# A change to a kernel

A Trainium2 kernel in raw Bass. Each change is traced through the code before it is run; then its result is given, and at the end why.

## The inputs

From the reference program:

~~~python
kernel_name = 'mk_gnn_ffn_d1_gnn_r32_7790d2'
~~~

The reference program's inputs, by name, type and shape:

~~~text
x: float32 [3125, 256]
src: int32 [50000]
dst: int32 [50000]
edge_attr_4: float32 [50000, 4]
edge_attr_8: float32 [50000, 8]
node_vec1: float32 [3125, 1]
L0_gnn_W_sc0: float32 [64, 64]
L0_gnn_W_sc1: float32 [64, 64]
L0_gnn_W_lin1_0: float32 [64, 64]
L0_gnn_W_lin1_1: float32 [64, 64]
L0_gnn_fc_w0: float32 [8, 64]
L0_gnn_fc_w1: float32 [64, 256]
L0_gnn_W_lin2_0: float32 [128, 64]
L0_gnn_W_lin2_1: float32 [128, 64]
L0_ffn_Wr: float32 [256, 8]
L0_ffn_W1s: float32 [256, 1024]
L0_ffn_b1s: float32 [1024]
L0_ffn_W2s: float32 [1024, 256]
L0_ffn_b2s: float32 [256]
L0_ffn_W1p: float32 [8, 256, 1024]
L0_ffn_b1p: float32 [8, 1024]
L0_ffn_W2p: float32 [8, 1024, 256]
L0_ffn_b2p: float32 [8, 256]
~~~

## The kernel

This version passes the check below. Parts that the changes do not touch are left out, as marked.

~~~python
from contextlib import ExitStack
import numpy as np
import concourse.bass as bass
from concourse import mybir
ALU = mybir.AluOpType
ACT = mybir.ActivationFunctionType
F32 = mybir.dt.float32
F32R = mybir.dt.float32r
I32 = mybir.dt.int32
AX_X = mybir.AxisListType.X
P = 128
NODES, FEAT, EDGES = 3125, 256, 50000
MUL, NB, RN, NUM_NEIGH = 64, 8, 64, 16.0
HID, EXPERTS = 1024, 8
EPS = 1e-5
NT = -(-NODES // P)
NPAD = NT * P
GROUP = 5
# ... lines 19 to 24 left out
SPAN = 64
BLOCKS = NPAD // SPAN
ITER = 8
PAIR = 2
TOK = 256
SUB = TOK // P
LEAST = 3
TILES = 2 * NPAD // TOK + 2 + LEAST * (EXPERTS - 2)
# ... lines 33 to 35 left out
KC = FEAT // P
FC = HID // P
# ... lines 38 to 46 left out
def at(i, n=1):
    return bass.ds(i, n)
def gnn_moe_kernel(nc, x, src_t, dst_t, dst_w, sh_t, ele_t, z_t, w_sc0, w_sc1, w_l0, w_l1, fc0, fc1, w_20, w_21,
# ... lines 50 to 56 left out
    xT_d = dram("xT_d", (2, P, KC, NPAD))
    base_d = dram("base_d", (NPAD, FEAT))
    slots_d = dram("slots_d", (SLOTS, 2), I32)
    with ExitStack() as whole:
        def keep(name, shape, dt=F32):
            return whole.enter_context(nc.sbuf_tensor(name, shape, dt))
        ident = keep("ident", [P, P])
        ones = keep("ones", [P, P])
        earlier = keep("earlier", [P, P])
        iota_row = keep("iota_row", [P, P])
        counts_i = keep("counts_i", [1, 2 * EXPERTS + 1], I32)
        pos_i = keep("pos_i", [P, NT, 2], I32)
        meta_i = keep("meta_i", [P, NT, 2, 2], I32)
        logits = keep("logits", [P, NT, EXPERTS])
        raw = keep("x_raw", [P, WW])
        whi0 = keep("x_whi0", [P, WW], F32R)
        wlo0 = keep("x_wlo0", [P, WW], F32R)
# ... lines 74 to 80 stand in the diff
            y_sb = gkeep("y_sb", [P, BLOCKS + 2, FEAT])
            zo = gkeep("zo", [P, NT])
            with ExitStack() as edges:
                def ekeep(name, shape, dt=F32):
                    return edges.enter_context(nc.sbuf_tensor(name, shape, dt))
                rounds_i = ekeep("rounds_i", [1, 1], I32)
                first_node = ekeep("first_node", [P, T])
                block_f = ekeep("block_f", [P, T])
                mask = ekeep("mask", [P, 2, T])
                residue = ekeep("residue", [P, T, C])
                src_sb = ekeep("src_sb", [P, T, C], I32)
# ... lines 92 to 98 left out
                u_w_in, x_end_in, base_out = (edges.enter_context(nc.semaphore(n)) for n in (
                    "u_w_in", "u_x_end_in", "base_out"))
                h_out = [edges.enter_context(nc.semaphore(f"h_out{i}")) for i in range(2)]
# ... lines 102 to 106 left out
    def link(ins):
        done[0] += 1
        ins.then_inc(sem, 1)
        eng.wait_ge(sem, done[0])
    return link
def node_block(nc, v):
    x, z_t, dst_w = v["x"], v["z_t"], v["dst_w"]
    zo, sh_all, base_d, raw = v["zo"], v["sh_all"], v["base_d"], v["raw"]
    ident, ones, earlier, iota_row = v["ident"], v["ones"], v["earlier"], v["iota_row"]
    h_tab, span_d = v["h_tab"], v["span_d"]
# ... lines 117 to 122 stand in the diff
            return ctx.enter_context(nc.sbuf_tensor(name, shape, dt))
        def pb(name):
            return ctx.enter_context(nc.psum_tensor(name, [P, 512], F32))
        def sem(name):
            return ctx.enter_context(nc.semaphore(name))
        s_sb = sb("s_sb", [P, NT, FEAT])
        x_sb = sb("x_sb", [P, NT, FEAT])
        z_sb = sb("z_sb", [P, NT])
        zi = sb("zi", [P, NT])
        zs = sb("zs", [P, NT])
# ... lines 133 to 153 left out
        rounds = sb("rounds", [P, 1])
# ... lines 155 to 160 left out
        offset = sb("offset", [P, T])
        residue_i = sb("residue_i", [P, T, C], I32)
        psT = [pb(f"node_psT{i}") for i in range(2)]
        psH = [pb(f"node_psH{i}") for i in range(2)]
        z_in, w_in, dst_in, tab_in = sem("z_in"), sem("nw_in"), sem("dst_in"), sem("tab_in")
        fc_in = sem("fc_in")
        x_in = [sem(f"x_in{g}") for g in range(NG)]
        span_out, span_in = sem("span_out"), sem("span_in")
        h_out, base_out = v["h_out"], v["base_out"]
        w_mix, u_w_in, mix_zero = v["w_mix"], v["u_w_in"], sem("mix_zero")
# ... lines 171 to 177 stand in the diff
        xn_ready, turned, xT_ready = sem("xn_ready"), sem("turned"), sem("xT_ready")
        mixed, h_ready, s_ready = sem("mixed"), sem("h_ready"), sem("s_ready")
        block = ctx.enter_context(nc.Block())
        @block.sync
        def _(sp):
            sp.dma_start(z_sb[:], z_t).then_inc(z_in, 16)
            for g in range(NG):
                if g == 1:
                    sp.dma_start(dst_i[:], dst_w).then_inc(dst_in, 16)
                    sp.wait_ge(x_in[0], 16)
                    sp.sem_inc(x_ready, 1)
                    sp.wait_ge(w_in, 16 * 8)
                sp.dma_start(x_sb[:, GROUP * g:GROUP * (g + 1), :],
                             x.rearrange("(t p) f -> p t f", p=P)[:, GROUP * g:GROUP * (g + 1), :]
                             ).then_inc(x_in[g], 16)
            for dst, src in ((src_sb, v["src_t"]), (dst_ti, v["dst_t"])):
                sp.dma_start(dst[:].rearrange("p t c -> p (t c)"), src).then_inc(tab_in, 16)
            sp.dma_start(sh_all[:].rearrange("p t c n -> p (t c n)"), v["sh_t"]).then_inc(tab_in, 16)
            for n, column in enumerate((1, 0, 3, 2)):
                sp.dma_start(fc_w[:, n, :], v["fc1"][:, MUL * column:MUL * (column + 1)]).then_inc(fc_in, 16)
            sp.wait_ge(fczero, 1)
            sp.wait_ge(pool_step, 2)
# ... lines 200 to 205 stand in the diff
                sp.wait_ge(x_in[g], 16)
                sp.sem_inc(x_ready, 1)
            sp.wait_ge(span_out, 16)
            sp.dma_start(span_all[:], span_d.rearrange("t (o c) -> o t c", o=1).to_broadcast([P, T, 2])
                         ).then_inc(span_in, 16)
            top, bottom = slice(0, MUL), slice(MUL, P)
            w_a, w_d = v["w_20"][0:MUL, :], v["w_20"][MUL:2 * MUL, :]
            w_b, w_c = v["w_21"][0:MUL, :], v["w_21"][MUL:2 * MUL, :]
            sp.wait_ge(mix_zero, 1)
            for part, half, side, cols, block_w in ((top, 0, 0, top, w_c), (bottom, 0, 0, bottom, w_c),
                                                    (top, 0, 1, top, w_b), (bottom, 0, 1, bottom, w_b),
                                                    (top, 1, 0, bottom, w_c), (bottom, 1, 0, top, w_a),
                                                    (top, 1, 1, bottom, w_b), (bottom, 1, 1, top, w_d)):
                sp.dma_start(w_mix[part, half, side, cols], block_w).then_inc(u_w_in, 16)
            sp.dma_start(v["wr"][:], v["w_r"].rearrange("(k p) e -> p k e", p=P)).then_inc(u_w_in, 16)
            sp.dma_start(v["b1_sb"][:].rearrange("p e f -> p (e f)"), v["b1"]).then_inc(u_w_in, 16)
            for g in range(NG):
                sp.wait_ge(based, (g + 1) * GROUP)
                sp.dma_start(base_d.rearrange("(t p) f -> p t f", p=P)[:, GROUP * g:GROUP * (g + 1), :],
# ... lines 225 to 230 stand in the diff
            link(pool.memset(wpair[:], 0.0))
            pool.memset(w_mix[:], 0.0).then_inc(mix_zero, 1)
            pool.sem_inc(wzero, 1)
            link(pool.memset(w0[:], 0.0))
            pool.sem_inc(fczero, 1)
            link(pool.memset(eps[:], EPS))
            link(pool.memset(ident[:], 0.0))
            link(pool.affine_select(out=ident[:], in_=ident[:], compare_op=ALU.not_equal, fill=1.0, base=0,
                                    pattern=[[-1, P]], channel_multiplier=1))
            pool.sem_inc(consts, 1)
            link(pool.memset(ones[:], 1.0))
            link(pool.affine_select(out=earlier[:], in_=ones[:], compare_op=ALU.is_ge, fill=0.0, base=-1,
                                    pattern=[[1, P]], channel_multiplier=-1))
            link(pool.iota(iota_row[:], [[1, P]], base=0, channel_multiplier=0,
# ... lines 245 to 251 stand in the diff
                    pool.wait_ge(s_ready, t + 1 + 2)
                    pool.sem_inc(base_go, 1)
                    s_row = s_sb[:, at(t), :].rearrange("p o f -> p (o f)")
                    x_row = x_sb[:, at(t), :].rearrange("p o f -> p (o f)")
                    pool.tensor_tensor(s_row[:, 0:MUL], s_row[:, 0:MUL], x_row[:, 0:MUL], ALU.add)
                    pool.tensor_tensor(s_row[:, MUL:].rearrange("p (c u) -> p c u", c=3),
                                       s_row[:, MUL:].rearrange("p (c u) -> p c u", c=3),
                                       x_row[:, MUL:].rearrange("p (u c) -> p c u", c=3), ALU.add).then_inc(based, 1)
            with pool.Fori(0, NG) as h:
                base_of(h)
        @block.vector
        def _(dve):
            link = chain_of(dve, dve_step)
            def normalize(g, tile):
                dve.wait_ge(x_ready, g + 1)
                dve.sem_inc(passed, 1)
                for j in range(GROUP):
                    ins = nc.vector.bn_stats(stats[:, j, :], x_sb[:, at(tile + j), :].rearrange("p o f -> p (o f)"))
# ... lines 270 to 278 left out
                for j in range(GROUP):
                    dve.wait_ge(turned, g * GROUP + j + 1)
                    row = x_sb[:, at(tile + j), :].rearrange("p o f -> p (o f)")
# ... lines 282 to 295 left out
            nc.vector.tensor_reduce(span[:, 1:2], dst_f[:], AX_X, ALU.max).then_inc(span_done, 1)
# ... lines 297 to 302 left out
            dve.wait_ge(pool_step, 10)
# ... lines 304 to 311 left out
            link(nc.vector.tensor_reduce(rounds[:], far_f[:], AX_X, ALU.max))
# ... lines 313 to 317 left out
            link(nc.vector.tensor_scalar(again[:, 1:2], rounds[:], 1.0, None, ALU.min))
            link(nc.vector.tensor_tensor(again[:, 0:1], again[:, 0:1], again[:, 1:2], ALU.max))
            link(nc.vector.tensor_scalar(rounds[:], rounds[:], 1.0, again[:, 0:1], ALU.add, ALU.add))
            link(nc.vector.tensor_copy(rounds_i[:], rounds[0:1, :]))
# ... lines 322 to 329 left out
        def _(act):
            act.wait_ge(wzero, 1)
            act.wait_ge(pool_step, 3)
            nc.scalar.activation(warm[:], eps[:], ACT.Sqrt)
            w_l0, w_l1, w_sc0, w_sc1 = v["w_l0"], v["w_l1"], v["w_sc0"], v["w_sc1"]
            for pair in range(2):
                for half, (lin, own) in enumerate([(w_l0, w_sc0), (w_l1, w_sc1)] if pair == 0
                                                  else [(w_l1, w_sc1)] * 2):
                    rows = slice(MUL * half, MUL * half + MUL)
                    act.dma_start(wpair[rows, pair, MUL * half:MUL * half + MUL], lin).then_inc(w_in, 16)
                    act.dma_start(wpair[rows, pair, 2 * MUL + MUL * half:3 * MUL + MUL * half], own
                                  ).then_inc(w_in, 16)
# ... lines 342 to 349 left out
            def copy_rows(h, g, q, j):
# ... lines 351 to 353 left out
                if j == 0:
                    act.wait_ge(h_out[q], 16 * h + 16)
                nc.scalar.activation(h_ring[:, q, j, :].rearrange("p (a w) -> p a w", a=2), pair[:, :, 0, :],
                                     ACT.Copy, scale=zi[:, at(t)]).then_inc(h_ready, 1)
                nc.scalar.activation(s_sb[:, at(t), :].rearrange("p o (a w) -> p (o a) w", a=2), pair[:, :, 1, :],
                                     ACT.Copy, scale=zs[:, at(t)]).then_inc(s_ready, 1)
            def group(h, q, more):
# ... lines 361 to 369 left out
                first = act.snap(g * GROUP) if more else g * GROUP
                act.wait_ge(h_ready, (g + 1) * GROUP)
                act.dma_start(h_tab.rearrange("(t p) f -> p t f", p=P)[:, at(first, GROUP), :],
                              h_ring[:, q, :, :]).then_inc(h_out[q], 16)
# ... lines 374 to 377 left out
            for q in range(2):
                act.sem_inc(h_out[q], 16)
# ... lines 380 to 385 left out
        def _(pe):
# ... lines 387 to 389 left out
            pe.wait_ge(pool_step, 5)
            pe.wait_ge(w_in, 16 * 8)
# ... lines 392 to 414 left out
            with pe.Fori(0, NG // 2) as h:
                for q in range(2):
                    group(h * 2 + q, q, True)
            group(NG - 1, 0, False)
def edge_block(nc, v):
    src_sb, dst_all, w0, fc_w, sh_all = v["src_sb"], v["dst_all"], v["w0"], v["fc_w"], v["sh_all"]
    raw, whi0, wlo0, w_in, iota_row, ident = v["raw"], v["whi0"], v["wlo0"], v["w_in"], v["iota_row"], v["ident"]
    first_node, rounds_i, y_sb = v["first_node"], v["rounds_i"], v["y_sb"]
    block_f, mask, residue = v["block_f"], v["mask"], v["residue"]
    zo, logits, base_d = v["zo"], v["logits"], v["base_d"]
# ... lines 425 to 431 stand in the diff
    CHUNK = 4
    ROOT_STEPS = 12
    CHUNKS = -(-T // CHUNK)
    ITERS = T // ITER
    IN_LOOP = ITERS - 1
    AWAY = 8192
    PIECE = WW // ITER
    MOST = PAIR + 1
    assert T - ITERS * ITER == 2 and PAIR == 2 and CHUNK * 2 == ITER and NT == 2 * ITERS + 1
    with ExitStack() as ctx:
        def sb(name, shape, dt=F32):
            return ctx.enter_context(nc.sbuf_tensor(name, shape, dt))
        def pb(name):
            return ctx.enter_context(nc.psum_tensor(name, [P, 512], F32))
        def sem(name):
            return ctx.enter_context(nc.semaphore(name))
# ... lines 448 to 462 left out
        xlo = sb("u_xlo", [P, KC, MOST * P], F32R)
# ... lines 464 to 481 left out
        psW = ctx.enter_context(nc.psum_tensor("psW", [P, C, 4, MUL], F32))
# ... lines 483 to 487 left out
        dve_step, pool_step = sem("edve_step"), sem("epool_step")
# ... lines 489 to 501 left out
        rows_out, rows_free, cols_out, cols_free = (sem(n) for n in ("u_rows_out", "u_rows_free", "u_cols_out",
                                                                     "u_cols_free"))
        u_go = sem("u_go")
        block = ctx.enter_context(nc.Block())
        LAST = ITERS - 1
        def parts(p):
            return MOST if isinstance(p, int) and p == LAST else PAIR
        def place(p):
            base = PAIR if isinstance(p, int) and p == LAST else 0
            return xnew_all[:, base:base + parts(p), :], xn_all[:, base:base + parts(p), :]
        @block.sync
        def _(sp):
            def e_load(r, c, b):
                steps = T - (CHUNKS - 1) * CHUNK if isinstance(c, int) and c == CHUNKS - 1 else CHUNK
                first_edge = c * (CHUNK * STEP) if isinstance(c, int) else sp.snap(c * (CHUNK * STEP))
                if isinstance(c, int) and c < 2:
# ... lines 518 to 520 left out
                sp.sem_inc(u_go, 1)
                for half in range(2):
                    sp.dma_start(e_st[b][NB * half:NB * (half + 1), 0:steps, :],
                                 ele_t[:, at(first_edge, steps * STEP)].rearrange(
                                     "b (t h e) -> b t h e", t=steps, h=2)[:, :, half, :]).then_inc(e_in[b], 16)
            def fetch_y(r, k, p):
                first = sp.snap(p * (2 * PAIR)) if not isinstance(p, int) else p * 2 * PAIR
                tile = sp.snap(p * PAIR) if not isinstance(p, int) else p * PAIR
                sp.wait_ge(turned, r * NT + p * PAIR + 1)
                sp.sem_inc(u_go, 1)
                sp.wait_ge(y_done, r * T + k * ITER + 1 + 2)
                sp.sem_inc(u_go, 1)
                sp.dma_start(y_st[:], y_sb[:, at(first, 2 * PAIR), :]).then_inc(y_in, 16)
                sp.wait_ge(xnew_done, r * NT + p * PAIR + 1)
                sp.sem_inc(u_go, 1)
                sp.dma_start(x_st[:], base_d.rearrange("(t p) f -> p t f", p=P)[:, at(tile, PAIR), :]).then_inc(y_in, 16)
            def store_rows(r, p):
                n = parts(p)
                first = sp.snap(p * PAIR) if not isinstance(p, int) else p * PAIR
# ... lines 540 to 560 stand in the diff
            e_load(0, 0, 0)
            e_load(0, 1, 1)
            R = sp.value_load(rounds_i[0:1, 0:1], min_val=1, max_val=BLOCKS + 2)
            sp.wait_ge(h_out[0], 16 * (NG // 2 + 2))
            sp.wait_ge(h_out[1], 16 * (NG // 2 + 1))
            sp.wait_ge(base_out, 16 * NG)
            sp.wait_ge(row_in[2], 16 * C)
# ... lines 568 to 575 stand in the diff
                e_load(r, 5, 1)
                with sp.Fori(2, ITERS - 1) as k:
                    fetch_y(r, k, k - 1)
                    e_load(r, k * 2 + 2, 0)
                    store_rows(r, k - 2)
                    rows_stored(r, k - 2)
                    e_load(r, k * 2 + 3, 1)
                    store_cols(r, k - 2)
                    cols_stored(r, k - 2)
                k = ITERS - 1
                fetch_y(r, k, k - 1)
                e_load(r, CHUNKS - 1, 0)
                store_rows(r, k - 2)
                rows_stored(r, k - 2)
                store_cols(r, k - 2)
                cols_stored(r, k - 2)
                for h, part in enumerate((v["cols_hi"], v["cols_lo"])):
# ... lines 593 to 603 stand in the diff
                    loads = (CHUNKS + 1 - c) // 2
                    sp.wait_ge(e_in[c], 32 * (r * loads + loads + 1))
                    sp.sem_inc(u_go, 1)
        @block.gpsimd
        def _(pool):
            link = chain_of(pool, pool_step)
            pool.wait_ge(h_out[0], 16 * (NG // 2 + 2))
            pool.wait_ge(h_out[1], 16 * (NG // 2 + 1))
            R = pool.value_load(rounds_i[0:1, 0:1], min_val=1, max_val=BLOCKS + 2)
            with pool.Fori(0, R) as r:
# ... lines 614 to 634 left out
        def _(act):
            R = act.value_load(rounds_i[0:1, 0:1], min_val=1, max_val=BLOCKS + 2)
# ... lines 637 to 641 left out
            def scale_hot(r, j, p):
                act.wait_ge(hot_done, r * T + j + 1)
                act.wait_ge(seg_done, r * T + j + 1)
                for c in range(C):
                    for n in range(4):
                        ins = nc.scalar.activation(hots[p][:, c, n, :], hot[p][:, c, :], ACT.Copy,
                                                   scale=sh_all[:, at(j), c, n:n + 1].rearrange("p o n -> p (o n)"))
# ... lines 649 to 653 left out
            def normalize(r, p):
                n = parts(p)
                xnew, xn = place(p)
                act.wait_ge(scaled, r * (LAST + 1) + p + 1)
                act.wait_ge(x_turned, r * (LAST + 1) + p + 1)
# ... lines 659 to 665 left out
            def copy_columns(r, p):
                n = parts(p)
                act.wait_ge(x_turned, r * (LAST + 1) + p + 2)
                act.wait_ge(scored, r * (LAST + 1) + p + 1)
                act.wait_ge(lo_done, r * (LAST + 1) + p + 1)
# ... lines 671 to 676 left out
                act.wait_ge(xT_ready, r * (LAST + 1) + p + 2)
                act.wait_ge(cols_free, r * (LAST + 1) + p + 1)
                nc.scalar.activation(xhi[:, :, 0:n * P], xT[:, :, 0:n * P], ACT.Copy).then_inc(hi_done, 1)
            def copy_logits(r, p):
                n = parts(p)
                act.wait_ge(scored, r * (LAST + 1) + p + 2)
                first = act.snap(p * PAIR) if not isinstance(p, int) else p * PAIR
                nc.scalar.activation(logits[:, at(first, n), :].rearrange("p t e -> p (t e)"),
                                     psX[:, 0:n * EXPERTS], ACT.Copy).then_inc(logits_out, 1)
            def split(r, i):
                part = slice(PIECE * i, PIECE * (i + 1))
                nc.scalar.activation(whi0[:, part], raw[:, part], ACT.Copy).then_inc(whi_part, 1)
            def turn_of(r, k, q, done=None, at_work=None):
                j = k * ITER + q
                if not (isinstance(j, int) and j + 2 >= T):
                    silu(r, j + 2, q % 2)
                if not (isinstance(j, int) and j + 1 >= T):
# ... lines 694 to 710 left out
            with act.Fori(0, R) as r:
# ... lines 712 to 716 left out
                act.wait_ge(w_in, 32)
# ... lines 718 to 720 left out
                with act.Fori(2, ITERS) as k:
                    for q in range(ITER):
                        turn_of(r, k, q, k - 2, k - 1)
                turn_of(r, ITERS, 0)
                for i in range(MOST):
                    copy_sums(r, LAST * PAIR + i, i)
                normalize(r, ITERS - 2)
                copy_columns(r, ITERS - 2)
                copy_logits(r, ITERS - 2)
                normalize(r, LAST)
                copy_columns(r, LAST)
                copy_logits(r, LAST)
            act.sem_inc(v["whi_done"], 1)
        @block.vector
        def _(dve):
# ... lines 736 to 742 left out
            R = dve.value_load(rounds_i[0:1, 0:1], min_val=1, max_val=BLOCKS + 2)
# ... lines 744 to 746 left out
            def one_hot(r, j, p):
                dve.wait_ge(hots_done, r * T + j + 1)
                nc.vector.tensor_tensor(hot[p][:], iota_row[:, 0:SPAN].unsqueeze(1).to_broadcast([P, C, SPAN]),
                                        key[:, at(j), :].rearrange("p o c -> p (o c)").unsqueeze(2).to_broadcast([P, C, SPAN]),
# ... lines 751 to 763 left out
            def add_y(r, j, p):
                low = dve.value_load(low_row[0:1, at(j)], min_val=0, max_val=BLOCKS)
                dve.wait_ge(seg_done, r * T + j + 1 + 2)
                dve.wait_ge(y_done, r * T + j + 2)
                for half in range(2):
                    acc = y_sb[:, at(low + half), :].rearrange("p o f -> p (o f)")
                    ins = nc.vector.scalar_tensor_tensor(out=acc, in0=psY[p][:, 0:FEAT],
                                                         scalar=mask[:, half, at(j)], in1=acc,
                                                         op0=ALU.mult, op1=ALU.add)
                ins.then_inc(y_done, 1)
            def graph_result(r, p, i):
                t = p * PAIR + i
                tail = isinstance(p, int) and p == LAST
                xnew, xn = place(p)
                dve.wait_ge(mixed, r * NT + t + 2)
                if i == 0 and not tail:
                    dve.wait_ge(rows_free, r * (LAST + 1) + p + 1)
                nc.vector.scalar_tensor_tensor(
                    out=xnew[:, i, :], in0=psM[i if tail else 0], scalar=zo[:, at(t)],
# ... lines 783 to 786 left out
                dve.sem_inc(u_go, 1)
                nc.vector.bn_stats(stats[:, i, :], xnew[:, i, :]).then_inc(stats_done, 1)
            def variance(r, p, part):
                n = parts(p)
                few = slice(0, n)
                rank = (r * (LAST + 1) + p) * ROOT_STEPS
                count = [(0, 1, 8)[part]]
# ... lines 794 to 802 left out
                if part == 0:
                    dve.wait_ge(stats_done, r * NT + p * PAIR + n)
                    dve.sem_inc(u_go, 1)
# ... lines 806 to 808 left out
                    dve.wait_ge(aggr_done, r * (LAST + 1) + p + 1)
                    dve.sem_inc(u_go, 1)
                    step(nc.vector.tensor_scalar(var[:, few], mv[:, few, 1], EPS, None, ALU.add))
                elif part == 1:
# ... lines 813 to 826 left out
                dve.sem_inc(u_go, 1)
            def low(r, p):
                n = parts(p)
                dve.wait_ge(hi_done, r * (LAST + 1) + p + 1)
                nc.vector.tensor_tensor(xlo[:, :, 0:n * P], xT[:, :, 0:n * P], xhi[:, :, 0:n * P].bitcast(F32),
                                        ALU.subtract).then_inc(lo_done, 1)
            def turn_of(r, k, q, done=None, at_work=None):
                j = k * ITER + q
                if not (isinstance(j, int) and j < 2):
                    add_y(r, j - 2, q % 2)
                if not (isinstance(j, int) and j + 1 >= T):
# ... lines 838 to 847 left out
            with dve.Fori(0, R) as r:
# ... lines 849 to 863 left out
                step(nc.vector.tensor_scalar(row_t[:], block_f[0:1, :], float(BLOCKS), None, ALU.min))
# ... lines 865 to 872 left out
                with dve.Fori(2, ITERS) as k:
                    for q in range(ITER):
                        turn_of(r, k, q, k - 2, k - 1)
                turn_of(r, ITERS, 0, ITERS - 2)
                turn_of(r, ITERS, 1, ITERS - 2)
                add_y(r, T - 2, 0)
                add_y(r, T - 1, 1)
                for part in range(3):
                    variance(r, ITERS - 2, part)
                dve.wait_ge(x_end_in, 16)
                for i in range(MOST):
                    graph_result(r, LAST, i)
                dve.wait_ge(xn_done, r * (LAST + 1) + LAST)
                dve.sem_inc(u_go, 1)
                for part in range(3):
                    variance(r, LAST, part)
                low(r, ITERS - 2)
                low(r, LAST)
        @block.tensor
        def _(pe):
            R = pe.value_load(rounds_i[0:1, 0:1], min_val=1, max_val=BLOCKS + 2)
# ... lines 894 to 907 left out
            def radial(r, j, p):
                pe.wait_ge(silu_done, r * T + j + 1 + 2)
                pe.wait_ge(prod_done, (r * T + j) * 2 + 2 * RING)
                for c in (0, 2, 1, 3):
                    part = slice(MUL * (c // 2), MUL * (c // 2) + MUL)
                    ins = nc.tensor.matmul(psW[:, c, :, :],
                                           hid[p][part, P * (c % 2):P * (c % 2) + P],
                                           fc_w[part, :, :], start=True, stop=True)
# ... lines 916 to 930 left out
            def turn(r, t, blocks, i=0):
                pe.wait_ge(yT_ready, r * NT + t + 1 - i)
                pe.sem_inc(u_go, 1)
                for b in range(2):
                    for half in range(2):
                        first = FEAT * b + P * half
                        ins = nc.tensor.transpose(psT[i][:, first:first + P], blocks[:, b, P * half:P * half + P],
                                                  ident[:])
                ins.then_inc(turned, 1)
            def mix(r, t, i=0):
# ... lines 941 to 943 left out
                for half in range(2):
                    cols = o[:, 1:3, :] if half == 0 else o[:, 0::3, :]
                    for side in range(2):
                        for b in range(2):
                            first = FEAT * b + P * half + MUL * side
                            ins = nc.tensor.matmul(cols[MUL * b:MUL * (b + 1)], yT[:, i, first:first + MUL],
                                                   w2[:, half, side, :], start=(side == 0), stop=(side == 1))
                ins.then_inc(mixed, 1)
            def turn_x(r, p):
                n = parts(p)
                xnew, xn = place(p)
                pe.wait_ge(xn_done, r * (LAST + 1) + p + 1)
                pe.wait_ge(logits_out, r * (LAST + 1) + p + 1)
# ... lines 957 to 964 left out
            def score(r, p):
                n = parts(p)
                pe.wait_ge(xT_ready, r * (LAST + 1) + p + 2)
# ... lines 968 to 972 left out
            def turn_of(r, k, q, done=None, at_work=None):
                j = k * ITER + q
                if not (isinstance(j, int) and j + 2 >= T):
                    hidden(r, k + (q + 2) // ITER, (q + 2) % ITER)
                if not (isinstance(j, int) and j + 1 >= T):
# ... lines 978 to 991 left out
            with pe.Fori(0, R) as r:
# ... lines 993 to 1000 left out
                with pe.Fori(2, ITERS) as k:
                    for q in range(ITER):
                        turn_of(r, k, q, k - 2, k - 1)
                turn_of(r, ITERS, 0)
                turn_of(r, ITERS, 1)
                pe.wait_ge(y_done, (r + 1) * T + 2)
                first = LAST * PAIR
                for i in range(MOST):
                    turn(r, first + i, y_sb[:, 2 * (first + i):2 * (first + i) + 2, :], i)
                for i in range(MOST):
                    mix(r, first + i, i)
                turn_x(r, ITERS - 2)
                score(r, ITERS - 2)
                turn_x(r, LAST)
                score(r, LAST)
# ... lines 1016 to 1107 left out
        link(nc.vector.scalar_tensor_tensor(out=slot[:], in0=start[:].unsqueeze(1).to_broadcast(TALL),
                                            scalar=float(TOK), in1=slot[:], op0=ALU.mult, op1=ALU.add))
# ... lines 1110 to 1118 left out
        link(nc.vector.scalar_tensor_tensor(out=pos[:], in0=row[:], scalar=float(PLACES), in1=pos[:],
                                            op0=ALU.mult, op1=ALU.add))
# ... lines 1121 to 1124 left out
def load_w1(eng, raw, w1, e, sem):
    eng.dma_start(raw[:, 0:KC * HID].rearrange("p (k f) -> p k f", k=KC),
                  w1[at(e)].rearrange("o (k p) f -> p (o k) f", p=P)).then_inc(sem, 16)
def load_w2(eng, raw, w2, e, sem):
    eng.dma_start(raw[:, KC * HID:].rearrange("p (k f) -> p k f", k=FC),
                  w2[at(e)].rearrange("o (k p) f -> p (o k) f", p=P)).then_inc(sem, 16)
def expert_blocks(nc, v):
    with ExitStack() as ctx:
        def sb(name, shape, dt=F32):
            return ctx.enter_context(nc.sbuf_tensor(name, shape, dt))
# ... lines 1135 to 1140 left out
        o_out, rows_in, index_set, gather_go, w1_in, w2_in = (ctx.enter_context(nc.semaphore(n)) for n in (
# ... lines 1142 to 1159 left out
def shared_block(nc, v):
    raw, whi, wlo, b1_sb, b2_sb = v["raw"], v["whi"], v["wlo"], v["b1_sb"], v["b2_sb"]
    w1, w2, out, xT_d, xnew_d, xn_d, slots_d = (v[k] for k in ("w1", "w2", "out", "xT_d", "xnew_d", "xn_d", "slots_d"))
    pos_i, meta_i, meta_all = v["pos_i"], v["meta_i"], v["meta_all"]
    with ExitStack() as ctx:
        def sb(name, shape, dt=F32):
            return ctx.enter_context(nc.sbuf_tensor(name, shape, dt))
        def pb(name):
            return ctx.enter_context(nc.psum_tensor(name, [P, 512], F32))
        def sem(name):
            return ctx.enter_context(nc.semaphore(name))
# ... lines 1171 to 1187 left out
        w_in, whi_done, wlo_done = v["w_in"], v["whi_done"], v["wlo_done"]
# ... lines 1189 to 1199 left out
        block = ctx.enter_context(nc.Block())
        WP = WW // (NG - 1)
        UP = 2 * FC
        @block.sync
        def _(sp):
            def load_xnew(tile):
                sp.dma_start(xnew[:], xnew_d.rearrange("(t p) f -> p t f", p=P)[:, at(tile, GROUP), :]
                             ).then_inc(xnew_in, 16)
            def store(tile):
                sp.dma_start(out[0:NPAD, :].rearrange("(t p) f -> p t f", p=P)[:, at(tile, GROUP), :], ob[:]
                             ).then_inc(o_out, 16)
            def load_columns(h, col):
# ... lines 1212 to 1217 stand in the diff
            sp.wait_ge(wlo_done, 1)
            load_w1(sp, raw, w1, 1, w_in)
            load_w2(sp, raw, w2, 1, w_in)
            sp.sem_inc(ob_free, 1)
            with sp.Fori(1, NG) as h:
                col = sp.snap(h * SH)
                tile = sp.snap(h * GROUP)
                before = sp.snap((h - 1) * GROUP)
                load_columns(h, col)
                sp.wait_ge(ob_done, h * GROUP + 1)
                store(before)
                load_xnew(tile)
                sp.wait_ge(o_out, h * 16)
                sp.sem_inc(ob_free, 1)
            sp.wait_ge(wlo_done, 2)
            load_w1(sp, raw, w1, 2, v["w1_in"])
            load_w2(sp, raw, w2, 2, v["w2_in"])
            sp.wait_ge(ob_done, NT + 1)
            store((NG - 1) * GROUP)
        @block.gpsimd
        def _(pool):
            pool.iota(falling[:], [[-1, EXPERTS]], base=EXPERTS, channel_multiplier=0,
                      allow_small_or_imprecise_dtypes=True)
            pool.iota(token_i[:], [[P, NT]], base=0, channel_multiplier=1).then_inc(r_consts, 1)
            def turn_of(n):
                points = [(up_done, i, 0) for i in range(1, UP, 2)] + [(up_done, UP, 0)] * 2
                points += [(down_done, 0, j) for j in (1, 2, 2, 3, 4)]
                g, (what, i, j) = 1 + n // len(points), points[n % len(points)]
                pool.wait_ge(what, g * UP + i if j == 0 else g * GROUP + j + GROUP)
            pool.wait_ge(placed, 1)
            for t in range(NT):
                g = t // GROUP
                if t % GROUP == 0 and g > 1:
                    pool.wait_ge(sent[g % 2], 32 * GROUP * (g // 2))
                for k in range(2):
                    turn_of(2 * t + k)
                    pool.sem_inc(send_go, 1)
                    pool.indirect_dma_start(
                        out=slots_d, out_offset=bass.IndirectOffsetOnAxis(ap=pos_i[:, t, k:k + 1], axis=0),
                        in_=meta_i[:, t, k, :], in_offset=None).then_inc(sent[g % 2], 16)
            pool.wait_ge(sent[0], 32 * GROUP * ((NG + 1) // 2))
            pool.wait_ge(sent[1], 32 * GROUP * (NG // 2))
            pool.dma_start(meta_all[:].rearrange("p n m c -> p (n m) c"), slots_d.rearrange("(p n) c -> p n c", p=P)
                           ).then_inc(meta_in, 16)
            pool.wait_ge(meta_in, 16)
            gather_rows(nc, pool, v, 0)
        @block.scalar
        def _(act):
            act.sem_inc(gelu_done, 4)
            nc.scalar.activation(warm[:, 0:1], v["ones"][:, 0:1], ACT.Exp)
            act.wait_ge(shift_done, 1)
            nc.scalar.activation(expd[:], shifted[:], ACT.Exp).then_inc(exp_done, 1)
            nc.scalar.activation(warm[:, 1:2], v["ones"][:, 0:1], ACT.Gelu)
            def hidden(g):
                def high(i):
                    f, half = i // 2, i % 2
                    act.wait_ge(gelu_done, g * UP + i + 1 + 4)
                    if i == 0:
                        act.wait_ge(down_done, g * GROUP + GROUP)
                    nc.scalar.activation(hhi[:, f, SHH * half:SHH * half + SHH], hf[i % 4][:], ACT.Copy
                                         ).then_inc(hhi_done, 1)
                for i in range(UP):
# ... lines 1280 to 1286 left out
            with act.Fori(0, NG - 1) as h:
                hidden(h)
                act.wait_ge(w_in, 64)
                part = at(h * WP, WP)
                nc.scalar.activation(whi[1][:, part], raw[:, part], ACT.Copy).then_inc(whi_part, 1)
            hidden(NG - 1)
            act.wait_ge(whi_part, NG - 1)
            act.sem_inc(whi_done, 1)
        @block.vector
        def _(dve):
# ... lines 1297 to 1305 left out
            def rows_ready(g):
                dve.wait_ge(xnew_in, 16 * (g + 1))
                if isinstance(g, int):
# ... lines 1309 to 1319 left out
                                        xnew[:, j, MUL:].rearrange("p (c u) -> p c u", c=3), ALU.add
                                        ).then_inc(ob_done, 1)
            def low_weights(n):
                half = n % 4 * (HID // 4)
                if n < 4:
                    parts = [w[:, 0:KC * HID].rearrange("p (k f) -> p k f", k=KC)[:, :, half:half + HID // 4]
                             for w in (wlo[0], raw, whi[0])]
                else:
                    first = KC * HID + (n - 4) * (FC * FEAT // 4)
                    parts = [w[:, first:first + FC * FEAT // 4] for w in (wlo[0], raw, whi[0])]
                nc.vector.tensor_tensor(parts[0], parts[1], parts[2].bitcast(F32), ALU.subtract
                                        ).then_inc(wlo_first, 1)
            for n in range(4):
                low_weights(n)
            shift()
            dve.sem_inc(hlo_done, 4)
            dve.sem_inc(ob_done, 1)
            for n in range(4, 8):
                low_weights(n)
            dve.wait_ge(wlo_first, 8)
            dve.sem_inc(wlo_done, 1)
            for i in range(UP):
                if i == 0:
                    dve.wait_ge(r_consts, 1)
                    softmax()
                    best_value(0)
                low(0, i)
                if i == 2:
# ... lines 1348 to 1373 left out
            with dve.Fori(0, NG - 1) as h:
# ... lines 1375 to 1380 left out
                part = at(h * WP, WP)
                nc.vector.tensor_tensor(wlo[1][:, part], raw[:, part], whi[1][:, part].bitcast(F32), ALU.subtract
# ... lines 1383 to 1386 left out
            dve.sem_inc(wlo_done, 1)
        @block.tensor
        def _(pe):
            pe.sem_inc(down_done, GROUP)
            def up(g, i):
                f, half = i // 2, i % 2
                if isinstance(g, int) and i % 4 == 0:
# ... lines 1394 to 1398 left out
            def down(g, j):
                t = g * GROUP + j
                if isinstance(g, int) and j == 0:
# ... lines 1402 to 1426 left out
def gather_rows(nc, pool, v, s):
    index, rows, meta_all = v["slot_index"], v["slot_rows"], v["meta_all"]
    for m in range(SUB):
        ins = pool.tensor_copy(index[:, m:m + 1], meta_all[:, at(s), m, 0:1].rearrange("p o c -> p (o c)"))
# ... lines 1431 to 1437 left out
def routed_block(nc, v):
# ... lines 1439 to 1441 left out
    with ExitStack() as ctx:
        def sb(name, shape, dt=F32):
            return ctx.enter_context(nc.sbuf_tensor(name, shape, dt))
        def pb(name):
            return ctx.enter_context(nc.psum_tensor(name, [P, 512], F32))
        def sem(name):
            return ctx.enter_context(nc.semaphore(name))
# ... lines 1449 to 1460 left out
        psB = ctx.enter_context(nc.psum_tensor("q_psB", [P, 2, 512 // FEAT, FEAT], F32))
# ... lines 1462 to 1469 left out
        block = ctx.enter_context(nc.Block())
        HALF_W = PIECES // 2
        def within(value, most=TILES - 1):
            return nc.s_assert_within(value, 0, most, skip_runtime_bounds_check_because=
                                      "the experts' tiles add up to TILES at most")
        def extent(eng, e):
            n = eng.value_load(counts_i[0:1, e:e + 1], min_val=LEAST, max_val=TILES)
            first = eng.value_load(counts_i[0:1, EXPERTS + e:EXPERTS + e + 1], min_val=LEAST * e, max_val=TILES - LEAST)
            return n, first
        def further(eng, n, first, tile):
            with eng.Fori(2, n) as i:
                tile(within(first + i))
        def piece(w, part, n):
            width = WW // PIECES
            return w[:, (part * HALF_W + n) * width:(part * HALF_W + n + 1) * width]
# ... lines 1485 to 1531 left out
        def _(act):
            act.sem_inc(gelu_done, 4)
            def columns(s):
# ... lines 1535 to 1537 left out
                nc.scalar.activation(xhi[:, at(side), :, :].rearrange("p o k n -> p (o k n)"), psX[:, 0:KC * TOK], ACT.Copy
# ... lines 1539 to 1550 left out
            for e in range(EXPERTS):
                n, first = extent(act, e)
                def split_w2(i, e=e, first=first):
                    if i == 0:
                        act.wait_ge(down_done, first + 1)
# ... lines 1556 to 1561 left out
                tile(first, e, split_w2 if e > 0 else None)
                tile(within(first + 1), e, split_w1 if e + 1 < EXPERTS else None)
                act.sem_inc(begun, 1)
                further(act, n, first, lambda s, e=e: tile(s, e))
        @block.vector
        def _(dve):
# ... lines 1568 to 1571 left out
            def split_x(s):
                side = dve.snap(s % 2)
                dve.wait_ge(xhi_done, s + 1)
                nc.vector.tensor_tensor(xlo[:, at(side), :, :].rearrange("p o k n -> p (o k n)"), psX[:, 0:KC * TOK],
                                        xhi[:, at(side), :, :].rearrange("p o k n -> p (o k n)").bitcast(F32),
# ... lines 1577 to 1584 left out
            def output(s, e, last=False):
                side = dve.snap(s % 2)
                rows_out = end_biased if last else biased
# ... lines 1588 to 1591 left out
                for m in range(SUB):
                    nc.vector.tensor_copy((end_index if last else index)[m][:], meta_all[:, at(done), m, 0:1].rearrange("p o c -> p (o c)"))
                    nc.vector.tensor_tensor(rows_out[:, m, :], psB[:, at(side), m, :].rearrange("p o f -> p (o f)"),
                                            b2_sb[:, e + 1, :], ALU.add).then_inc(biased_done, 1)
                for m in range(SUB):
                    dve.wait_ge(biased_done, s * SUB + m + 1)
                    nc.vector.tensor_scalar((end_ob if last else ob)[m][:], rows_out[:, m, :],
                                            meta_all[:, at(done), m, 1:2].rearrange("p o c -> p (o c)").bitcast(F32),
# ... lines 1600 to 1615 left out
            for e in range(EXPERTS):
                n, first = extent(dve, e)
# ... lines 1618 to 1627 left out
                tile(first, e, (first, e - 1) if e > 0 else None, split_w2 if e > 0 else None)
                last = e == EXPERTS - 1
                tile(within(first + 1), e, (within(first + 1), e - 1) if e > 0 else None,
                     None if last else split_w1, late=(within(first + 2), e) if last else None,
                     turn=0 if last else 4)
                dve.sem_inc(begun, 1)
                further(dve, n, first, lambda s, e=e, last=last:
                        tile(s, e, None if last else (s, e), late=(within(s + 1, TILES), e) if last else None))
            output(first + n + 1, EXPERTS - 1, True)
        @block.tensor
        def _(pe):
# ... lines 1639 to 1647 left out
            def down(s, e, f, side, fresh=False):
# ... lines 1649 to 1655 left out
                for m in range(SUB):
                    for k, (a, w) in enumerate(((hhi, whi[1 - h]), (hhi, wlo[1 - h]), (hlo, whi[1 - h]))):
                        ins = nc.tensor.matmul(psB[:, at(side), m, :].rearrange("p o f -> p (o f)"),
# ... lines 1659 to 1663 left out
            def tile(s, e, done=None, fresh=False, apart=False):
# ... lines 1665 to 1671 left out
                for f in range(FC):
# ... lines 1673 to 1677 left out
                    up_product(nc, psA[f % 4][:, 0:TOK], whi[1 - h], wlo[1 - h],
                               lambda k: xhi[:, at(side), k, :].rearrange("p o n -> p (o n)"),
                               lambda k: xlo[:, at(side), k, :].rearrange("p o n -> p (o n)"), f).then_inc(up_done, 1)
# ... lines 1681 to 1684 left out
            for e in range(EXPERTS):
                n, first = extent(pe, e)
# ... lines 1687 to 1689 left out
                tile(first, e, (within(first - 1), e - 1) if e > 0 else None)
                tile(within(first + 1), e, (first, e), e > 0)
                further(pe, n, first, lambda s, e=e: tile(s, e, (within(s - 1), e), apart=e == EXPERTS - 1))
            last = within(first + n - 1)
# ... lines 1694 to 1740 left out
~~~

## The check

Each version is built for the chip and then run in the instruction-level simulator with its race detector on. The run must end, and the outputs must be finite and agree with the reference within bounds. A version can fail by a data race, a semaphore race, a deadlock, NaN or inf, wrong values, a read of memory that it has not written, or a refusal by the build. The simulator fills memory that was never written with NaN and refuses most reads of bytes that still belong to an earlier tile.

## Change 1, to the kernel above

~~~diff
--- before.py
+++ after.py
@@ -74,7 +74,9 @@
         b1_sb = keep("x_b1", [P, EXPERTS + 1, FC])
         cols_hi = keep("cols_hi", [P, KC, SH], F32R)
         cols_lo = keep("cols_lo", [P, KC, SH], F32R)
-        w_in, whi_done, wlo_done = (whole.enter_context(nc.semaphore(n)) for n in ("w_in", "whi_done", "wlo_done"))
+        w_in, whi_done, wlo_done, end_out, end_stored = (whole.enter_context(nc.semaphore(n)) for n in (
+            "w_in", "whi_done", "wlo_done", "end_out", "end_stored"))
+        rounds = []
         with ExitStack() as graph:
             def gkeep(name, shape, dt=F32):
                 return graph.enter_context(nc.sbuf_tensor(name, shape, dt))
@@ -117,6 +119,7 @@
     first_node, rounds_i, y_sb = v["first_node"], v["rounds_i"], v["y_sb"]
     block_f, mask, residue = v["block_f"], v["mask"], v["residue"]
     src_sb, dst_all, w0, fc_w = v["src_sb"], v["dst_all"], v["w0"], v["fc_w"]
+    ZERO = (BLOCKS + 2) // 3
     assert NG % 2 == 1
     with ExitStack() as ctx:
         def sb(name, shape, dt=F32):
@@ -171,7 +174,7 @@
         based, base_go = sem("based"), sem("base_go")
         consts, wzero, zscaled, fczero = sem("consts"), sem("wzero"), sem("zscaled"), sem("fczero")
         pool_step, dve_step = sem("pool_step"), sem("dve_step")
-        span_done = sem("span_done")
+        span_done, y_zero = sem("span_done"), sem("y_zero")
         passed = sem("passed")
         x_ready, stats_done, aggr_done, root_done = sem("x_ready"), sem("stats_done"), sem("aggr_done"), sem("root_done")
         rstd_done = sem("rstd_done")
@@ -200,6 +203,10 @@
             for half in range(2):
                 sp.dma_start(w0[NB * half:NB * (half + 1), MUL * half:MUL * (half + 1)], v["fc0"][0:NB, 0:MUL]
                              ).then_inc(fc_in, 16)
+            sp.wait_ge(pool_step, 11)
+            for i in range(2):
+                first = BLOCKS + 2 - ZERO * (i + 1)
+                sp.dma_start(y_sb[:, first:first + ZERO, :], y_sb[:, 0:ZERO, :]).then_inc(y_zero, 16)
             sp.wait_ge(span_done, 1)
             sp.dma_start(span_d, span[:]).then_inc(span_out, 16)
             for g in range(1, NG):
@@ -225,6 +232,7 @@
                              s_sb[:, GROUP * g:GROUP * (g + 1), :]).then_inc(base_out, 16)
             sp.wait_ge(fc_in, 16 * 6)
             sp.wait_ge(tab_in, 48)
+            sp.wait_ge(y_zero, 32)
         @block.gpsimd
         def _(pool):
             link = chain_of(pool, pool_step)
@@ -245,7 +253,7 @@
                            allow_small_or_imprecise_dtypes=True))
             link(pool.iota(own_i[:], [[0, 1]], base=0, channel_multiplier=1))
             link(pool.iota(limit_i[:], [[PAIR * P, NT // 2 + 1], [0, ITER]], base=0, channel_multiplier=0))
-            link(pool.memset(y_sb[:], 0.0))
+            link(pool.memset(y_sb[:, 0:BLOCKS + 2 - 2 * ZERO, :], 0.0))
             def base_of(g):
                 for j in range(GROUP):
                     t = g * GROUP + j
@@ -425,7 +433,7 @@
     h_tab, ele_t, slots_d, out = v["h_tab"], v["ele_t"], v["slots_d"], v["out"]
     xnew_d, xn_d, xT_d = v["xnew_d"], v["xn_d"], v["xT_d"]
     w2, wr, x_end, u_w_in, x_end_in = v["w_mix"], v["wr"], v["x_end"], v["u_w_in"], v["x_end_in"]
-    h_out, base_out = v["h_out"], v["base_out"]
+    h_out, base_out, end_out = v["h_out"], v["base_out"], v["end_out"]
     PART = STEP // 2
     RING = 4
     USES = [-(-(T - i) // ITER) for i in range(ITER)]
@@ -540,21 +548,23 @@
                 sp.wait_ge(xn_done, r * (LAST + 1) + p + 1)
                 sp.sem_inc(u_go, 1)
                 xnew, xn = place(p)
+                landing = end_out if isinstance(p, int) and p == LAST else rows_out
                 for src, dst in ((xnew, xnew_d), (xn, xn_d)):
                     sp.dma_start(dst[0:NPAD, :].rearrange("(t p) f -> p t f", p=P)[:, at(first, n), :], src[:, 0:n, :]
-                                 ).then_inc(rows_out, 16)
+                                 ).then_inc(landing, 16)
             def rows_stored(r, p):
-                sp.wait_ge(rows_out, 32 * (r * (LAST + 1) + p + 1))
+                sp.wait_ge(rows_out, 32 * (r * LAST + p + 1))
                 sp.sem_inc(rows_free, 1)
             def store_cols(r, p):
                 n = parts(p)
                 first = sp.snap(p * (PAIR * P)) if not isinstance(p, int) else p * PAIR * P
                 sp.wait_ge(lo_done, r * (LAST + 1) + p + 2)
                 sp.sem_inc(u_go, 1)
+                landing = end_out if isinstance(p, int) and p == LAST else cols_out
                 for h, part in enumerate((xhi, xlo)):
-                    sp.dma_start(xT_d[h, :, :, at(first, n * P)], part[:, :, 0:n * P].bitcast(F32)).then_inc(cols_out, 16)
+                    sp.dma_start(xT_d[h, :, :, at(first, n * P)], part[:, :, 0:n * P].bitcast(F32)).then_inc(landing, 16)
             def cols_stored(r, p):
-                sp.wait_ge(cols_out, 32 * (r * (LAST + 1) + p + 1))
+                sp.wait_ge(cols_out, 32 * (r * LAST + p + 1))
                 sp.sem_inc(cols_free, 1)
             sp.sem_inc(rows_free, 1)
             sp.sem_inc(cols_free, 1)
@@ -568,8 +578,12 @@
             load_w1(sp, raw, v["w1"], 0, w_in)
             load_w2(sp, raw, v["w2"], 0, w_in)
             sp.dma_start(x_end[:], base_d.rearrange("(t p) f -> p t f", p=P)[:, NT - MOST:, :]).then_inc(x_end_in, 16)
+            sp.sem_inc(end_out, 64)
+            v["rounds"].append(R)
             with sp.Fori(0, R) as r:
                 e_load(r, 2, 0)
+                sp.wait_ge(end_out, 64 * r + 64)
+                sp.sem_inc(u_go, 1)
                 e_load(r, 3, 1)
                 e_load(r, 4, 0)
                 fetch_y(r, 1, 0)
@@ -593,11 +607,14 @@
                     sp.dma_start(part[:].bitcast(F32), xT_d[h, :, :, 0:SH]).then_inc(cols_in, 16)
                 e_load(r + 1, 0, 0)
                 e_load(r + 1, 1, 1)
-                for p in range(ITERS - 2, LAST + 1):
-                    store_rows(r, p)
-                    rows_stored(r, p)
-                    store_cols(r, p)
-                    cols_stored(r, p)
+                store_rows(r, ITERS - 2)
+                rows_stored(r, ITERS - 2)
+                store_cols(r, ITERS - 2)
+                cols_stored(r, ITERS - 2)
+                store_rows(r, LAST)
+                sp.sem_inc(rows_free, 1)
+                store_cols(r, LAST)
+                sp.sem_inc(cols_free, 1)
                 sp.wait_ge(cols_in, r * 32 + 32)
                 sp.sem_inc(u_go, 1)
                 for c in range(2):
@@ -1212,6 +1229,8 @@
                 sp.wait_ge(up_done, h * UP)
                 for i, part in enumerate((xhi, xlo)):
                     sp.dma_start(part[:].bitcast(F32), xT_d[i, :, :, at(col, SH)]).then_inc(xT_in, 16)
+            sp.wait_ge(v["end_out"], v["rounds"][0] * 64 + 64)
+            sp.sem_inc(v["end_stored"], 1)
             sp.dma_start(b2_sb[:], v["b2"].rearrange("(o e) f -> o e f", o=1).to_broadcast([P, EXPERTS + 1, FEAT])
                          ).then_inc(b_in, 16)
             load_xnew(0)
~~~

### Trace

1. Diff, in order.
- Top level: new semaphores `end_out` and `end_stored`, and a Python list `rounds`.
- `node_block`: `ZERO`, semaphore `y_zero`, a wait `pool_step` 11 and two SBUF-to-SBUF DMAs on `y_sb`, a closing wait `y_zero` 32, and a shorter Pool memset.
- `edge_block`: `store_rows` and `store_cols` for `LAST` now land on `end_out`. `rows_out` and `cols_out` counts use `LAST` per round. There is a 64 preset, a wait at each round's start, and no wait after the last stores.
- `shared_block`: SP waits `end_out` for `R*64+64`, then increments `end_stored`.

2. Constants. NT = 25, NPAD = 3200 and BLOCKS = 50, so `y_sb` has 52 blocks. The assertion `NT == 2 * ITERS + 1` gives ITERS = 12, T = 98, LAST = 11 and MOST = 3.

3. Does the zeroing cover `y_sb`? ZERO = 52 // 3 = 17. The memset covers blocks 0:18. DMA i=0 writes 35:52 and i=1 writes 18:35. Both read 0:17, so nothing overlaps and nothing is missed. Each partition moves 17·256·4 = 17408 contiguous bytes, and the operands are F32 SBUF on both sides, issued from SP.

4. Is `pool_step` 11 the `y_sb` memset? The links are wpair 1, w0 2, eps 3, ident 4, affine 5, ones 6, earlier 7, iota_row 8, own_i 9, limit_i 10, y_sb 11. The existing waits agree: `pe.wait_ge(pool_step, 5)` is for ident and `dve.wait_ge(pool_step, 10)` is for limit_i. Pool reaches 11 on its own chain with no wait on SP, so SP cannot lock there. `sp.wait_ge(y_zero, 32)` requires both full completions, which is what the Trainium skill's DMA page asks, before the block ends and before `add_y` touches `y_sb`.

5. Counts within a round. `rows_out` now receives 32 for each p = 0..10, so 352 per round. The wait is `32 * (r * LAST + p + 1)`: r=0, p=0 gives 32; r=0, p=10 gives 352; r=1, p=0 gives 384. All match, and `cols_out` is identical. `rows_free` and `cols_free` still gain 12 per round plus the initial 1, matching the readers' `r * (LAST + 1) + p + 1`.

6. `end_out`. The preset is 64, and each round adds 2·16 rows and 2·16 columns = 64. The wait in round r is 64r + 64: r=0 is met by the preset, r=1 needs 128, and the final wait is 64R + 64. Each threshold is the full total issued so far, so no partial sum from a later DMA can meet it. SP issues the next round's last stores only after that wait. No hang.

7. Can round r+1 overwrite sources still being read? `cols_free` for LAST is raised without completion, so `copy_columns(r+1, 0)` could see permission early. However, SP executes `wait_ge(end_out, 64r + 64)` before `e_load(r, 3, 1)` and `fetch_y(r, 1, 0)`. The first `xhi`/`xlo` writes of a round need that round's p=0 graph result, hence the `y_in` loads issued after that wait. The rows of LAST use blocks 2:5 of `xnew_all`, rewritten only at the round's end. Closed.

8. DRAM within the round. `cols_hi` loads `xT_d[..., 0:SH]`, one group's columns at the start, while LAST writes columns from 2816 to 3199. Disjoint for a group of five tiles, 640 columns.

9. DRAM readers later. `load_xnew(0)` follows the new wait on SP, as do the `xT_d` loads. Pool's `gather_rows` reads `xn_d` after `turn_of` waits such as `up_done` ≥ UP + 1. Group 1 takes columns from `load_columns(1)`, issued after the SP wait. Ordered.

10. Names. `v["rounds"]`, `v["end_out"]` and `v["end_stored"]` need `v` to carry the outer names; the line that builds `v` is left out. R is a loaded value used later by the same engine SP; the register's lifetime across blocks is not shown.

11. Removed waits at the end of the last round: `rows_stored(r, LAST)` and `cols_stored(r, LAST)`. They also guaranteed that the DMAs had finished reading `xnew_all`, `xn_all`, `xhi` and `xlo`. `u_xlo` is made by `edge_block`'s own `ctx`, so its bytes are released on leaving that block. What still holds SP there? Only `cols_in` and the two `e_in` waits. Those are other DMAs, issued before the LAST stores, so they prove nothing about them.

12. Who writes released bytes in `shared_block`? SP's wait orders only SP and whatever follows its loads. Nobody waits on `end_stored`: the diff adds no such wait and older lines cannot name it. ACT runs `hidden(0)`, writing `hhi` after `gelu_done` and a preset `down_done`. Group 0's columns sit in the kept `cols_hi` and `cols_lo`. DVE runs `softmax()` scratch and `low(0, i)` before any printed SP-dependent wait. The printed lines order none of these after `end_out`.

13. Do addresses meet? After the graph scope closes, allocation starts again at the old `y_sb`, which took 53248 bytes. Graph and edge tables follow, some 15 to 25 KB, then the edge scratch with the four stored buffers somewhere inside. The later side holds a second weight pair (2·16 KB), `b2_sb` (9 KB), `xnew`/`ob` (10 KB), and `hhi`/`hlo` of about 8·640·4 = 20 KB each. It also holds the softmax arrays, so over 120 KB in all. Its range reaches well into the edge scratch, and `hhi`, `hlo` and router scratch lie in the upper part. The exact offsets are in omitted lines, so overlap is likely rather than proved.

14. Could `whi[1]`, `xnew` or `b2_sb` be the ones overlapping instead? Those are ordered: `b2_sb` and `xnew` are loaded after SP's wait, and `whi[1]` waits `w_in` 64. Only the ACT, DVE and Pool scratch is exposed.

15. Weighing. Counts, coverage and DRAM order close. The open point is the in-flight LAST store reading edge scratch that another engine reuses in `shared_block`, with only SP held by `end_out`. The forecast is a data race on SBUF. A pass remains possible if the layout places only SP-ordered buffers over those sources.

Verdict before the run: it fails with a data race (chance of passing: 42 in 100).

### Result

The version read memory that it had not written, or went out of bounds.

~~~text
RuntimeError: Attempt to read data for sbuf tensor u_xlo (id: 84) accessed memory that's potentially conflicting with
  - r_falling (line 1183, 
~~~

## Trying a fix

Step 12 found the fault. The store of `u_xlo` is the read refused, and `r_falling` is the conflicting Pool scratch; the message is cut after line 1183. Pool, ACT and DVE each need `end_stored` before their first scratch write, because only SP waits for `end_out`.

~~~diff
--- before.py
+++ after.py
@@ -1256,4 +1256,5 @@
         @block.gpsimd
         def _(pool):
+            pool.wait_ge(v["end_stored"], 1)
             pool.iota(falling[:], [[-1, EXPERTS]], base=EXPERTS, channel_multiplier=0,
                       allow_small_or_imprecise_dtypes=True)
@@ -1284,4 +1285,5 @@
         def _(act):
             act.sem_inc(gelu_done, 4)
+            act.wait_ge(v["end_stored"], 1)
             nc.scalar.activation(warm[:, 0:1], v["ones"][:, 0:1], ACT.Exp)
             act.wait_ge(shift_done, 1)
@@ -1314,4 +1316,5 @@
         @block.vector
         def _(dve):
+            dve.wait_ge(v["end_stored"], 1)
             link = chain_of(dve, r_step)
             (shift, softmax, best_value, best_expert, choose, gates, counts, doubling, tiles_needed, first_tiles,
~~~

SP raises `end_stored` once, after all 64R + 64 counts of `end_out`, so scratch writes on the three engines follow the stores' last reads. SP needs nothing from them first, so no cycle arises, and one increment meets three waits of 1. TensorE writes only PSUM. The remaining risks are the register behind `v["rounds"][0]`, which must survive into the later block, and a race in the later blocks that the refusal hid. Neither shows in the printed lines. Chance of passing: 84 in 100.

The patched version passed the check.

The run confirms that the patched version passes, with the register wait intact; it was not run on a chip. It cures the fault. The DVE wait adds more order than needed: it stands before `low_weights(0)` to `low_weights(3)`, whose output is likely the kept `wlo0`, so they can no longer overlap the last stores. After the last round ACT, DVE and Pool again wait for the stores of `LAST`, as they did at the end of the block before the change. What is kept is that in earlier rounds SP waits for them only in the next round, and that two DMAs zero most of `y_sb`. The ACT and DVE hunks were not tested alone, and their scratch addresses are in left-out lines.

## Why change 1 failed

The rule that decides is the check's own: the simulator refuses most reads through a tensor whose bytes another tensor has since written. Before the change, `rows_stored(r, LAST)` and `cols_stored(r, LAST)` made SP wait for the full counts of `rows_out` and `cols_out` before `edge_block` ended and released its scratch. After it, SP leaves the block with these stores in flight, and Pool's `pool.iota(falling[:], ...)` in `shared_block` comes after no wait for `end_out`.

A chip could be harmed (not run): the Trainium skill's DMA page makes the full completion count the evidence that a transfer has finished, so `xT_d` could receive overwritten bytes.

The trace in hindsight. Steps 11 and 12 reached the mechanism. Step 15 went wrong in naming the outcome: "The forecast is a data race on SBUF". It did not weigh the check's own sentence, "refuses most reads of bytes that still belong to an earlier tile". The late reader is a DMA through a released tensor, so a refusal on ownership was a printed candidate for the first report.

Step 12 listed ACT and DVE but skipped the barest case, `pool.iota(falling[:], ...)`, which is Pool's first instruction and had no wait; step 14 mentioned Pool scratch only in passing. Step 12's remark on `softmax()` holds, since `dve.wait_ge(r_consts, 1)` follows Pool's two iotas and not `end_out`. It left out `shift()`, which DVE runs before even that wait.

Step 13's "over 120 KB in all" does not follow from its items: 32768 + 9216 + 10240 + 40960 = 93184 bytes, which is 91 KiB, before the router arrays. The printed figures do not support its claim that router scratch lies "in the upper part".

To carry over. When a completion wait moves from the end of one block into a single engine's stream in the next, check every other engine's writes into reallocated SBUF, not only its first, until one is ordered after that wait. If the late DMA still uses a released tensor, weigh the checker's ownership refusal before calling it a data race.
